# A change to a kernel

A Trainium2 kernel in raw Bass. Each change is traced through the code before it is run; then its result is given, and at the end why.

## The inputs

From the reference program:

~~~python
kernel_name = 'mk_cond_resid_d2_seqx_r4_0b37c4'
~~~

The reference program's inputs, by name, type and shape:

~~~text
x: float32 [8, 256, 256]
cond_1024: float32 [8, 256]
L0_cond_weight: float32 [256, 256]
L1_cond_Wxz: float32 [256, 256]
L1_cond_bxz: float32 [256]
L1_cond_Whz: float32 [256, 256]
L1_cond_bhz: float32 [256]
L1_cond_Wxr: float32 [256, 256]
L1_cond_bxr: float32 [256]
L1_cond_Whr: float32 [256, 256]
L1_cond_bhr: float32 [256]
L1_cond_Wxh: float32 [256, 256]
L1_cond_bxh: float32 [256]
L1_cond_Whh: float32 [256, 256]
L1_cond_bhh: float32 [256]
L1_cond_Whq: float32 [256, 256]
L1_cond_bhq: float32 [256]
~~~

## The kernel

This version passes the check below.

~~~python
import concourse.bass as bass
from concourse import mybir
from contextlib import ExitStack
def modulated_linear_then_gru(
    nc: bass.Bass,
    x_cm: bass.AP,
    cond_cm: bass.AP,
    w_mod_cm: bass.AP,
    w_in_cm: bass.AP,
    w_rec_cm: bass.AP,
    w_out_cm: bass.AP,
    gate_bias: bass.AP,
    out_bias: bass.AP,
    out: bass.AP,
):
    fp32 = mybir.dt.float32
    bf16 = mybir.dt.bfloat16
    ALU = mybir.AluOpType
    ACT = mybir.ActivationFunctionType
    P = 128
    KC = x_cm.shape[1]
    C = P * KC
    B = cond_cm.shape[2]
    T = x_cm.shape[2] // B
    BLOCK = 16
    BC = BLOCK * B
    BODY = 2 * BLOCK
    ITERS = T // BODY
    NB = T // BLOCK
    GROUPS = 4
    GC = T * B // GROUPS
    PARTS = 3
    R, Z, G = 0, 1, 2
    EPS = 1e-8
    SCALE = float(C) ** -0.5
    ctx = ExitStack()
    with ctx:
        def sb(name, shape, dt=fp32):
            return ctx.enter_context(nc.sbuf_tensor(name, shape, dt))
        def pb(name):
            return ctx.enter_context(nc.psum_tensor(name, [P, 512], fp32))
        def sem(name):
            return ctx.enter_context(nc.semaphore(name))
        x = sb("x", [P, KC, T * B])
        x1 = sb("x1", [P, KC, (1 + NB + 1) * BC])
        cond = sb("cond", [P, KC, B])
        w_mod = sb("w_mod", [P, KC, C])
        w_in = sb("w_in", [P, 3, KC, C])
        w_rec = sb("w_rec", [P, 3, KC, C])
        w_rest = sb("w_rest", [P, 3, KC, C])
        w_part = [sb(f"w_part{i}", [P, 3, KC, C], bf16) for i in range(PARTS)]
        w_out = sb("w_out", [P, KC, C])
        bq = sb("bq", [P, KC])
        bias = sb("bias", [96, 3, C])
        bias_hi = sb("bias_hi", [96, 3, C], bf16)
        bias_rest = sb("bias_rest", [96, 3, C])
        bias_mid = sb("bias_mid", [96, 3, C], bf16)
        bias_rest2 = sb("bias_rest2", [96, 3, C])
        bias_parts = sb("bias_parts", [96, 3, C], bf16)
        ones = sb("ones", [96, BC], bf16)
        ys = sb("ys", [P, KC, B])
        ys_sq = sb("ys_sq", [P, KC, B])
        w_mod_sq = sb("w_mod_sq", [P, KC, C])
        d_sq = sb("d_sq", [P, KC, B])
        minus_half = sb("minus_half", [P, KC, B])
        d = sb("d", [P, KC, B])
        xs = sb("xs", [P, KC, T, B])
        lin = sb("lin", [P, KC, T, B])
        PART = 3 * B
        hidden = sb("hidden", [P, KC, BODY, PARTS * PART])
        r_hidden = sb("r_hidden", [P, KC, PARTS, B])
        r_gate = sb("r_gate", [P, KC, B])
        z_sum = sb("z_sum", [P, KC, B])
        z_pre = sb("z_pre", [P, KC, B])
        scan_mul = sb("scan_mul", [P, KC, PART])
        result = sb("result", [P, 2, KC, BC])
        hidden_bf = hidden[:, :, :, :].bitcast(bf16)
        r_hidden_bf = r_hidden[:, :, :, :].rearrange("p k g b -> p k (g b)").bitcast(bf16)
        every_chunk = slice(0, KC)
        def h_word(k, slot, part=0):
            return hidden[:, k, slot, PART * part + 2:PART * (part + 1):3]
        def h_parts(k, slot, lo, hi):
            return hidden_bf[:, k, slot, 2 * PART * lo + 5:2 * PART * hi:6]
        def rh_parts(k, lo, hi):
            return r_hidden_bf[:, k, 2 * B * lo + 1:2 * B * hi:2]
        chunk_bank = [[pb(f"chunk_bank{p}{k}") for k in range(KC)] for p in range(2)]
        z_bank = [pb(f"z_bank{p}") for p in range(2)]
        z_rec_bank = pb("z_rec_bank")
        y_bank = pb("y_bank")
        lin_bank = [chunk_bank[1], [z_bank[1], y_bank]]
        def pre(parity, gate, m, lo, hi):
            if gate == Z:
                return z_bank[parity][:, m * BC + lo * B:m * BC + hi * B]
            at = 0 if gate == R else BC
            return chunk_bank[parity][m][:, at + lo * B:at + hi * B]
        ld_cond, ld_wmod, ld_bias, ld_bq = sem("ld_cond"), sem("ld_wmod"), sem("ld_bias"), sem("ld_bq")
        ld_x = [sem(f"ld_x{i}") for i in range(GROUPS)]
        ld_win, ld_wrec, ld_wout = sem("ld_win"), sem("ld_wrec"), sem("ld_wout")
        dve_step = sem("dve_step")
        ys_ready = sem("ys_ready")
        wsq_ready = sem("wsq_ready")
        dsq_ready = sem("dsq_ready")
        d_sq_ready = sem("d_sq_ready")
        exponent_ready = sem("exponent_ready")
        d_ready = sem("d_ready")
        bias_ready = sem("bias_ready")
        part_ready = sem("part_ready")
        rest_ready = sem("rest_ready")
        xs_ready = sem("xs_ready")
        linp_ready = sem("linp_ready")
        lin_ready = sem("lin_ready")
        x1_ready = sem("x1_ready")
        y_ready = sem("y_ready")
        res_ready = sem("res_ready")
        stored = [sem(f"stored{q}") for q in range(2)]
        pre_r = [sem(f"pre_r{k}") for k in range(KC)]
        rec_z = sem("rec_z")
        pre_g = [sem(f"pre_g{k}") for k in range(KC)]
        r_ready = [sem(f"r_ready{k}") for k in range(KC)]
        g_ready = [sem(f"g_ready{k}") for k in range(KC)]
        rh_ready = [sem(f"rh_ready{k}") for k in range(KC)]
        rh_rest = sem("rh_rest")
        rh_rest2 = sem("rh_rest2")
        z_summed = sem("z_summed")
        pre_z = sem("pre_z")
        h_ready = [sem(f"h_ready{k}") for k in range(KC)]
        h_rest = [sem(f"h_rest{k}") for k in range(KC)]
        h_rest2 = sem("h_rest2")
        block = ctx.enter_context(nc.Block())
        @block.sync
        def _(sp):
            sp.dma_start(cond[:, :, :], cond_cm).then_inc(ld_cond, 16)
            for q in range(2):
                sp.sem_inc(stored[q], 16)
            sp.dma_start(x[:, :, 0:GC], x_cm[:, :, 0:GC]).then_inc(ld_x[0], 16)
            sp.dma_start(w_rec[:, :, :, :], w_rec_cm).then_inc(ld_wrec, 16)
            for i in range(1, GROUPS):
                at = slice(i * GC, (i + 1) * GC)
                sp.dma_start(x[:, :, at], x_cm[:, :, at]).then_inc(ld_x[i], 16)
            sp.dma_start(w_out[:, :, :], w_out_cm).then_inc(ld_wout, 16)
            def store(n, parity):
                sp.wait_ge(res_ready, (n + 1) * KC)
                sp.dma_start(out[:, :, bass.ds(n * BC, BC)], result[:, 1 - parity, :, :]
                             ).then_inc(stored[1 - parity], 16)
            with sp.Fori(0, ITERS) as it:
                for p in range(2):
                    store(it * 2 + p, p)
            store(NB, 0)
            sp.wait_ge(stored[0], 16 + 16 * ITERS)
            sp.wait_ge(stored[1], 16 + 16 * (ITERS + 1))
        @block.gpsimd
        def _(pool):
            nc.gpsimd.memset(minus_half[:, :, :], -0.5).then_inc(exponent_ready, 1)
            nc.gpsimd.memset(x1[:, :, 0:BC], 0.0)
            nc.gpsimd.memset(x1[:, :, (1 + NB) * BC:], 0.0).then_inc(x1_ready, 1)
            pool.wait_ge(exponent_ready, 1)
            pool.wait_ge(d_sq_ready, 1)
            nc.gpsimd.tensor_tensor(d[:, :, :], d_sq[:, :, :], minus_half[:, :, :], ALU.pow).then_inc(d_ready, 1)
            for i in range(GROUPS):
                pool.wait_ge(lin_ready, i + 1)
                for k in range(KC):
                    add = nc.gpsimd.tensor_tensor(
                        x1[:, k, BC + i * GC:BC + (i + 1) * GC],
                        lin[:, k, :, :].rearrange("p t b -> p (t b)")[:, i * GC:(i + 1) * GC],
                        x[:, k, i * GC:(i + 1) * GC], ALU.add)
                add.then_inc(x1_ready, 1)
        @block.scalar
        def _(act):
            act.dma_start(w_mod[:, :, :], w_mod_cm).then_inc(ld_wmod, 16)
            act.dma_start(bias[:, :, :], gate_bias).then_inc(ld_bias, 16)
            act.dma_start(w_in[:, :, :, :], w_in_cm).then_inc(ld_win, 16)
            act.dma_start(bq[:, :], out_bias).then_inc(ld_bq, 16)
            act.wait_ge(ld_wrec, 16)
            nc.scalar.activation(w_part[0][:, :, :, :], w_rec[:, :, :, :], ACT.Copy).then_inc(part_ready, 1)
            act.wait_ge(rest_ready, 1)
            nc.scalar.activation(w_part[1][:, :, :, :], w_rest[:, :, :, :], ACT.Copy).then_inc(part_ready, 1)
            with act.Fori(0, ITERS) as it:
                for s in range(BODY):
                    t = it * BODY + s
                    p, j = s // BLOCK, s % BLOCK
                    for k in range(KC):
                        act.wait_ge(pre_r[k], t + 1)
                        nc.scalar.activation(r_gate[:, k, :], pre(p, R, k, j, j + 1),
                                             ACT.Sigmoid).then_inc(r_ready[k], 1)
                    act.wait_ge(pre_z, t + 1)
                    nc.scalar.activation(scan_mul[:, :, 2::3], z_pre[:, :, :], ACT.Sigmoid, scale=-1.0)
                    for k in range(KC):
                        act.wait_ge(pre_g[k], t + 1)
                        nc.scalar.activation(hidden[:, k, (s - 1) % BODY, 3:3 + PART:3], pre(p, G, k, j, j + 1),
                                             ACT.Tanh).then_inc(g_ready[k], 1)
        @block.vector
        def _(dve):
            done = [0]
            def own(ins):
                done[0] += 1
                ins.then_inc(dve_step, 1)
                dve.wait_ge(dve_step, done[0])
            def split_h(slot, t1):
                for k in range(KC):
                    dve.wait_ge(h_ready[k], t1)
                    nc.vector.tensor_tensor(h_word(k, slot, 1), h_word(k, slot), h_parts(k, slot, 0, 1), ALU.subtract
                                            ).then_inc(h_rest[k], 1)
                dve.wait_ge(h_rest[1], t1)
                nc.vector.tensor_tensor(h_word(every_chunk, slot, 2), h_word(every_chunk, slot, 1),
                                        h_parts(every_chunk, slot, 1, 2), ALU.subtract).then_inc(h_rest2, 1)
                nc.vector.tensor_copy(hidden[:, :, slot, 4:4 + PART:3], h_word(every_chunk, slot))
            dve.wait_ge(ld_cond, 16)
            own(nc.vector.tensor_scalar(ys[:, :, :], cond[:, :, :], SCALE, None, ALU.mult))
            nc.vector.tensor_tensor(ys_sq[:, :, :], ys[:, :, :], ys[:, :, :], ALU.mult).then_inc(ys_ready, 1)
            dve.wait_ge(ld_wmod, 16)
            nc.vector.tensor_tensor(w_mod_sq[:, :, :], w_mod[:, :, :], w_mod[:, :, :], ALU.mult).then_inc(wsq_ready, 1)
            def scale_x(i):
                dve.wait_ge(ld_x[i], 16)
                steps = slice(i * T // GROUPS, (i + 1) * T // GROUPS)
                for k in range(KC):
                    mul = nc.vector.tensor_tensor(
                        xs[:, k, steps, :], x[:, k, i * GC:(i + 1) * GC].rearrange("p (t b) -> p t b", b=B),
                        ys[:, k, :].unsqueeze(1).to_broadcast([P, T // GROUPS, B]), ALU.mult)
                mul.then_inc(xs_ready, 1)
            def modulate(i):
                dve.wait_ge(linp_ready, i + 1)
                steps = slice(i * T // GROUPS, (i + 1) * T // GROUPS)
                for k in range(KC):
                    mul = nc.vector.tensor_tensor(
                        lin[:, k, steps, :], lin_bank[i % 2][k][:, :].rearrange("p (t b) -> p t b", b=B),
                        d[:, k, :].unsqueeze(1).to_broadcast([P, T // GROUPS, B]), ALU.mult)
                mul.then_inc(lin_ready, 1)
            scale_x(0)
            own(nc.vector.memset(hidden[:, :, :, :], 0.0))
            for k in range(KC):
                nc.vector.tensor_copy(h_word(k, BODY - 1), cond[:, k, :]).then_inc(h_ready[k], 1)
            dve.wait_ge(dsq_ready, 1)
            nc.vector.tensor_scalar(d_sq[:, :, :], z_rec_bank[:, 0:KC * B].rearrange("p (k b) -> p k b", k=KC),
                                    EPS, None, ALU.add).then_inc(d_sq_ready, 1)
            split_h(BODY - 1, 1)
            own(nc.vector.memset(scan_mul[:, :, :], 0.0))
            own(nc.vector.memset(scan_mul[:, :, 1::3], -1.0))
            own(nc.vector.memset(ones[:, :], 1.0))
            for i in range(1, GROUPS):
                scale_x(i)
                if i == 1:
                    dve.wait_ge(d_ready, 1)
                modulate(i - 1)
                if i == 1:
                    dve.wait_ge(ld_bias, 16)
                    own(nc.vector.tensor_copy(bias_hi[:, :, :], bias[:, :, :]))
                    own(nc.vector.tensor_tensor(bias_rest[:, :, :], bias[:, :, :], bias_hi[:, :, :], ALU.subtract))
                    own(nc.vector.tensor_copy(bias_mid[:, :, :], bias_rest[:, :, :]))
                    own(nc.vector.tensor_tensor(bias_rest2[:, :, :], bias_rest[:, :, :], bias_mid[:, :, :],
                                                ALU.subtract))
                    nc.vector.tensor_copy(bias_parts[0:32, :, :], bias_hi[0:32, :, :])
                    nc.vector.tensor_copy(bias_parts[32:64, :, :], bias_mid[32:64, :, :])
                    nc.vector.tensor_copy(bias_parts[64:96, :, :], bias_rest2[64:96, :, :]).then_inc(bias_ready, 1)
                if i == 2:
                    dve.wait_ge(part_ready, 1)
                    nc.vector.tensor_tensor(w_rest[:, :, :, :], w_rec[:, :, :, :], w_part[0][:, :, :, :],
                                            ALU.subtract).then_inc(rest_ready, 1)
            modulate(GROUPS - 1)
            dve.wait_ge(part_ready, 2)
            nc.vector.tensor_tensor(w_part[2][:, :, :, :], w_rest[:, :, :, :], w_part[1][:, :, :, :],
                                    ALU.subtract).then_inc(rest_ready, 1)
            dve.wait_ge(ld_bq, 16)
            def finish(it, n, parity, k):
                if k == 0:
                    dve.wait_ge(stored[1 - parity], it * 16 + 16)
                nc.vector.scalar_tensor_tensor(
                    out=result[:, 1 - parity, k, :], in0=y_bank[:, k * BC:(k + 1) * BC], scalar=bq[:, k:k + 1],
                    in1=x1[:, k, bass.ds(n * BC, BC)], op0=ALU.add, op1=ALU.add).then_inc(res_ready, 1)
            with dve.Fori(0, ITERS) as it:
                for s in range(BODY):
                    t = it * BODY + s
                    p, j = s // BLOCK, s % BLOCK
                    n = it * 2 + p
                    before = (s - 1) % BODY
                    for k in range(KC):
                        dve.wait_ge(r_ready[k], t + 1)
                        nc.vector.tensor_tensor(r_hidden[:, k, 0, :], r_gate[:, k, :], h_word(k, before),
                                                ALU.mult).then_inc(rh_ready[k], 1)
                    dve.wait_ge(rh_ready[1], t + 1)
                    nc.vector.tensor_tensor(r_hidden[:, :, 1, :], r_hidden[:, :, 0, :],
                                            r_hidden_bf[:, :, 1:2 * B:2], ALU.subtract).then_inc(rh_rest, 1)
                    dve.wait_ge(rec_z, t + 1)
                    nc.vector.tensor_reduce(
                        z_sum[:, :, :],
                        z_rec_bank[:, 0:KC * PARTS * B].rearrange("p (m g b) -> p m b g", m=KC, g=PARTS),
                        axis=mybir.AxisListType.X, op=ALU.add).then_inc(z_summed, 1)
                    dve.wait_ge(rh_rest, t + 1)
                    nc.vector.tensor_tensor(r_hidden[:, :, 2, :], r_hidden[:, :, 1, :],
                                            r_hidden_bf[:, :, 2 * B + 1:4 * B:2], ALU.subtract).then_inc(rh_rest2, 1)
                    dve.wait_ge(z_summed, t + 1)
                    nc.vector.tensor_tensor(
                        z_pre[:, :, :], z_sum[:, :, :],
                        z_bank[p][:, 0:KC * BC].rearrange("p (m c) -> p m c", m=KC)[:, :, j * B:(j + 1) * B],
                        ALU.add).then_inc(pre_z, 1)
                    if j in (8, 9):
                        if j == 8:
                            dve.wait_ge(y_ready, n + 1)
                        finish(it, n, p, j - 8)
                    for k in range(KC):
                        dve.wait_ge(g_ready[k], t + 1)
                        nc.vector.tensor_tensor_scan(hidden[:, k, s, 0:PART], scan_mul[:, k, :],
                                                     hidden[:, k, before, 2:2 + PART], 0.0, ALU.mult, ALU.add
                                                     ).then_inc(h_ready[k], 1)
                    split_h(s, t + 2)
            dve.wait_ge(y_ready, NB + 1)
            for k in range(KC):
                finish(ITERS, NB, 0, k)
        @block.tensor
        def _(pe):
            def product(cols, w, m, moving, first):
                for k in range(KC):
                    mm = nc.tensor.matmul(cols, w[:, k, m * P:(m + 1) * P], moving(k),
                                          start=(first and k == 0), stop=True, skip_group_check=True)
                return mm
            def in_tile(n, parity, gate, m, k):
                first = k == 0 and (gate == R or (gate == Z and m == 0))
                return nc.tensor.matmul(pre(parity, gate, m, 0, BLOCK), w_in[:, gate, k, m * P:(m + 1) * P],
                                        x1[:, k, bass.ds((n + 1) * BC, BC)],
                                        start=first, stop=True, skip_group_check=True)
            def in_bias(parity, gate, m):
                return nc.tensor.matmul(pre(parity, gate, m, 0, BLOCK), bias_parts[:, gate, m * P:(m + 1) * P],
                                        ones[:, :], start=False, stop=True, skip_group_check=True)
            def out_tile(parity, m, k):
                return nc.tensor.matmul(y_bank[:, m * BC:(m + 1) * BC], w_out[:, k, m * P:(m + 1) * P],
                                        h_word(k, slice(parity * BLOCK, (parity + 1) * BLOCK)),
                                        start=(m == 0 and k == 0), stop=True, skip_group_check=True)
            def rec(cols, gate, m, k, wp, moving, first=False):
                return nc.tensor.matmul(cols, w_part[wp][:, gate, k, m * P:(m + 1) * P], moving,
                                        start=first, stop=True, skip_group_check=True)
            pe.wait_ge(ys_ready, 1)
            pe.wait_ge(wsq_ready, 1)
            for m in range(KC):
                mm = product(z_rec_bank[:, m * B:(m + 1) * B], w_mod_sq, m, lambda k: ys_sq[:, k, :], m == 0)
            mm.then_inc(dsq_ready, 1)
            pe.wait_ge(ld_wmod, 16)
            for i in range(GROUPS):
                pe.wait_ge(xs_ready, i + 1)
                if i >= 2:
                    pe.wait_ge(lin_ready, i - 1)
                for m in range(KC):
                    mm = product(lin_bank[i % 2][m][:, :], w_mod, m,
                                 lambda k: xs[:, k, i * T // GROUPS:(i + 1) * T // GROUPS, :]
                                 .rearrange("p t b -> p (t b)"), True)
                mm.then_inc(linp_ready, 1)
                if i == 1:
                    pe.wait_ge(ld_win, 16)
                    pe.wait_ge(bias_ready, 1)
                    pe.wait_ge(x1_ready, 2)
                    for gate in (R, Z, G):
                        for m in range(KC):
                            for k in range(KC):
                                in_tile(0, 0, gate, m, k)
                            in_bias(0, gate, m)
            pe.wait_ge(lin_ready, GROUPS)
            pe.wait_ge(x1_ready, 1 + GROUPS)
            pe.wait_ge(part_ready, 2)
            pe.wait_ge(rest_ready, 2)
            pe.wait_ge(ld_wout, 16)
            OUT_AT = {1: (0, 0), 2: (0, 1), 3: (1, 0), 4: (1, 1)}
            IN_AT = {j: c for j, c in zip((0, 5, 6, 7, 8, 9, 10, 11, 12, 13, 14, 15),
                                          [(g, m, k) for g in (R, Z, G) for m in range(KC) for k in range(KC)])}
            FIRST_PART = ((0, 0), (1, 0), (0, 1), (1, 1))
            with pe.Fori(0, ITERS) as it:
                for s in range(BODY):
                    t = it * BODY + s
                    p, j = s // BLOCK, s % BLOCK
                    n = it * 2 + p
                    before = (s - 1) % BODY
                    for k, m in FIRST_PART:
                        if m == 0:
                            pe.wait_ge(h_ready[k], t + 1)
                        for wp in range(PARTS):
                            rec(pre(p, R, m, j, j + 1), R, m, k, wp, h_parts(k, before, 0, 1))
                    for k in range(KC):
                        pe.wait_ge(h_rest[k], t + 1)
                        for m in range(KC):
                            for wp in range(2):
                                rec(pre(p, R, m, j, j + 1), R, m, k, wp, h_parts(k, before, 1, 2))
                    pe.wait_ge(h_rest2, t + 1)
                    for m in range(KC):
                        for k in range(KC):
                            mm = rec(pre(p, R, m, j, j + 1), R, m, k, 0, h_parts(k, before, 2, 3))
                        mm.then_inc(pre_r[m], 1)
                    for m in range(KC):
                        for k in range(KC):
                            for wp in range(3):
                                mm = rec(z_rec_bank[:, m * PARTS * B:(m + 1) * PARTS * B], Z, m, k, wp,
                                         h_parts(k, before, 0, PARTS), m == 0 and k == 0 and wp == 0)
                    mm.then_inc(rec_z, 1)
                    for k, m in FIRST_PART:
                        if m == 0:
                            pe.wait_ge(rh_ready[k], t + 1)
                        for wp in range(PARTS):
                            rec(pre(p, G, m, j, j + 1), G, m, k, wp, rh_parts(k, 0, 1))
                    pe.wait_ge(rh_rest, t + 1)
                    for m in range(KC):
                        for k in range(KC):
                            for wp in range(2):
                                rec(pre(p, G, m, j, j + 1), G, m, k, wp, rh_parts(k, 1, 2))
                    pe.wait_ge(rh_rest2, t + 1)
                    for m in range(KC):
                        for k in range(KC):
                            mm = rec(pre(p, G, m, j, j + 1), G, m, k, 0, rh_parts(k, 2, 3))
                        mm.then_inc(pre_g[m], 1)
                    if j in OUT_AT:
                        m, k = OUT_AT[j]
                        if m == 0 and k == 0 and p == 1:
                            pe.wait_ge(res_ready, n * KC)
                        mm = out_tile(1 - p, m, k)
                        if m == KC - 1 and k == KC - 1:
                            mm.then_inc(y_ready, 1)
                    if j in IN_AT:
                        gate, m, k = IN_AT[j]
                        in_tile(n + 1, 1 - p, gate, m, k)
                        if k == KC - 1:
                            in_bias(1 - p, gate, m)
            for k in range(KC):
                pe.wait_ge(h_ready[k], T + 1)
            pe.wait_ge(res_ready, KC * NB)
            for m in range(KC):
                for k in range(KC):
                    mm = out_tile(1, m, k)
            mm.then_inc(y_ready, 1)
def kernel(**inputs):
    import numpy as np
    import concourse.bacc as bacc
    from concourse.bass_utils import run_bass_kernel_spmd
    def channel_major(a):
        return np.ascontiguousarray(np.asarray(a).T.reshape(-1, 128, a.shape[0]).transpose(1, 0, 2))
    x = np.asarray(inputs["x"])
    nb, nt, nch = x.shape
    w = {g: (inputs[f"L1_cond_Wx{g}"], inputs[f"L1_cond_Wh{g}"]) for g in "rzh"}
    bias = np.zeros((96, 3, nch), x.dtype)
    for i, g in enumerate("rzh"):
        for row in (0, 32, 64):
            bias[row, i] = inputs[f"L1_cond_bx{g}"]
            bias[row + 1, i] = inputs[f"L1_cond_bh{g}"]
    arrays = {
        "x_cm": channel_major(x.transpose(1, 0, 2).reshape(nt * nb, nch)),
        "cond_cm": channel_major(inputs["cond_1024"]),
        "w_mod_cm": channel_major(np.asarray(inputs["L0_cond_weight"]).T),
        "w_in_cm": np.ascontiguousarray(np.stack([channel_major(w[g][0]) for g in "rzh"], 1)),
        "w_rec_cm": np.ascontiguousarray(np.stack([channel_major(w[g][1]) for g in "rzh"], 1)),
        "w_out_cm": channel_major(inputs["L1_cond_Whq"]),
        "gate_bias": bias,
        "out_bias": np.ascontiguousarray(np.asarray(inputs["L1_cond_bhq"]).reshape(-1, 128).T),
    }
    nc = bacc.Bacc("TRN2", target_bir_lowering=False, num_devices=1)
    args = [nc.dram_tensor(k, a.shape, mybir.dt.from_np(a.dtype), kind="ExternalInput").ap() for k, a in arrays.items()]
    out = nc.dram_tensor("out_cm", (128, nch // 128, (nt + 16) * nb), mybir.dt.from_np(x.dtype), kind="ExternalOutput").ap()
    modulated_linear_then_gru(nc, *args, out)
    got = run_bass_kernel_spmd(nc, [arrays], core_ids=[0]).results[0]["out_cm"]
    return np.ascontiguousarray(got[:, :, 16 * nb:].reshape(128, nch // 128, nt, nb).transpose(3, 2, 1, 0).reshape(nb, nt, nch))
~~~

## The check

Each version is built for the chip and then run in the instruction-level simulator with its race detector on. The run must end, and the outputs must be finite and agree with the reference within bounds. A version can fail by a data race, a semaphore race, a deadlock, NaN or inf, wrong values, a read of memory that it has not written, or a refusal by the build. The simulator fills memory that was never written with NaN and refuses most reads of bytes that still belong to an earlier tile.

## Change 1, to the kernel above

~~~diff
--- before.py
+++ after.py
@@ -366,20 +366,20 @@
                     p, j = s // BLOCK, s % BLOCK
                     n = it * 2 + p
                     before = (s - 1) % BODY
-                    for k, m in FIRST_PART:
-                        if m == 0:
-                            pe.wait_ge(h_ready[k], t + 1)
-                        for wp in range(PARTS):
-                            rec(pre(p, R, m, j, j + 1), R, m, k, wp, h_parts(k, before, 0, 1))
+                    for k in range(KC):
+                        pe.wait_ge(h_ready[k], t + 1)
+                        for m in range(KC):
+                            rec(pre(p, R, m, j, j + 1), R, m, k, 2, h_parts(k, before, 0, 1))
                     for k in range(KC):
                         pe.wait_ge(h_rest[k], t + 1)
                         for m in range(KC):
-                            for wp in range(2):
-                                rec(pre(p, R, m, j, j + 1), R, m, k, wp, h_parts(k, before, 1, 2))
+                            for g in range(2):
+                                rec(pre(p, R, m, j, j + 1), R, m, k, 1, h_parts(k, before, g, g + 1))
                     pe.wait_ge(h_rest2, t + 1)
                     for m in range(KC):
                         for k in range(KC):
-                            mm = rec(pre(p, R, m, j, j + 1), R, m, k, 0, h_parts(k, before, 2, 3))
+                            for g in range(3):
+                                mm = rec(pre(p, R, m, j, j + 1), R, m, k, 0, h_parts(k, before, g, g + 1))
                         mm.then_inc(pre_r[m], 1)
                     for m in range(KC):
                         for k in range(KC):
@@ -387,20 +387,20 @@
                                 mm = rec(z_rec_bank[:, m * PARTS * B:(m + 1) * PARTS * B], Z, m, k, wp,
                                          h_parts(k, before, 0, PARTS), m == 0 and k == 0 and wp == 0)
                     mm.then_inc(rec_z, 1)
-                    for k, m in FIRST_PART:
-                        if m == 0:
-                            pe.wait_ge(rh_ready[k], t + 1)
-                        for wp in range(PARTS):
-                            rec(pre(p, G, m, j, j + 1), G, m, k, wp, rh_parts(k, 0, 1))
+                    for k in range(KC):
+                        pe.wait_ge(rh_ready[k], t + 1)
+                        for m in range(KC):
+                            rec(pre(p, G, m, j, j + 1), G, m, k, 2, rh_parts(k, 0, 1))
                     pe.wait_ge(rh_rest, t + 1)
                     for m in range(KC):
                         for k in range(KC):
-                            for wp in range(2):
-                                rec(pre(p, G, m, j, j + 1), G, m, k, wp, rh_parts(k, 1, 2))
+                            for g in range(2):
+                                rec(pre(p, G, m, j, j + 1), G, m, k, 1, rh_parts(k, g, g + 1))
                     pe.wait_ge(rh_rest2, t + 1)
                     for m in range(KC):
                         for k in range(KC):
-                            mm = rec(pre(p, G, m, j, j + 1), G, m, k, 0, rh_parts(k, 2, 3))
+                            for g in range(3):
+                                mm = rec(pre(p, G, m, j, j + 1), G, m, k, 0, rh_parts(k, g, g + 1))
                         mm.then_inc(pre_g[m], 1)
                     if j in OUT_AT:
                         m, k = OUT_AT[j]
~~~

### Trace

1. Hunks, in order.
   - Hunk 1a, R first pass: `FIRST_PART` order with three weight parts becomes k outer, m inner, weight part 2 on h part 0. It touches `chunk_bank[p][0]`, `chunk_bank[p][1]` and `h_ready[k]`.
   - Hunk 1b, R second pass after `h_rest[k]`: weight part 1 on h parts 0 and 1.
   - Hunk 1c, R third pass after `h_rest2`: weight part 0 on h parts 0, 1, 2; `pre_r[m]` still fires on the last matmul of each m.
   - Hunk 2a, G first pass: k outer, m inner, weight part 2 on rh part 0, after `rh_ready[k]`.
   - Hunk 2b, G second pass after `rh_rest`: weight part 1 on rh parts 0 and 1.
   - Hunk 2c, G third pass after `rh_rest2`: weight part 0 on rh parts 0, 1, 2; `pre_g[m]` is on the last matmul of each m.

2. Is the set of products kept? Before, as (weight part, h part): (0,0),(1,0),(2,0),(0,1),(1,1),(0,2) for each k and m. After: (2,0); (1,0),(1,1); (0,0),(0,1),(0,2). The same six pairs appear, 24 matmuls per gate per step with KC = 2. Only the fp32 addition order differs, small terms first. Values are equivalent.

3. Does the accumulation still start properly? All R and G `rec` calls use `first=False`. They add onto columns that `in_tile` and `in_bias` wrote, with `start` on the R tile at k == 0 of each chunk bank. No start flag moves, so the written bits stay as before.

4. Are the moving operands ready? Part 0 of h for chunk k is written by the scan that increments `h_ready[k]`, or by the first `tensor_copy` for t = 0. It is read after `pe.wait_ge(h_ready[k], t + 1)`. Part 1 is read after `h_rest[k]`, and part 2 after `h_rest2`. In 1b the g = 0 read needs only the earlier wait. In 1c all three waits have passed. For G, part 0 follows `rh_ready[k]`, part 1 `rh_rest`, and part 2 `rh_rest2`. Slices `h_parts(k, before, g, g + 1)` yield B bf16 elements at index 2·PART·g + 5, step 6; these shapes were already used. Operands are legal.

5. Are part 0 bytes overwritten while the later reads run? `r_hidden[:, k, 0, :]` is rewritten at t+1 after `r_ready[k]` reaches t+2, which needs `pre_r[k]` from a PE matmul issued after all G matmuls of t. The Trainium skill states that matmuls start and complete in program order, so the longer read window is covered. For `hidden`, tanh writes words 3, 6, ..., and the DVE copy writes words 4, 7, ...; part 0 occupies words 2, 5, .... The Z matmuls already read part 0 later than any R matmul does.

6. Now the bank ownership of each first pass. `pre(parity, R, m, ...)` and `pre(parity, G, m, ...)` both lie in `chunk_bank[parity][m]`, R at column 0 and G at column BC. ACT reads R of bank m in the sigmoid for k = m, and G of bank m in the tanh for k = m. The question is which wait lets PE write bank 1 after ACT's read of bank 1.

7. Old G order at t = 0, p = 0: (k,m) = (0,0) waits `rh_ready[0]` >= 1, (1,0) waits `rh_ready[1]` >= 1, then (0,1),(1,1). Bank 1 was first written after `rh_ready[1]`, whose DVE multiply waits `r_ready[1]`, incremented by the sigmoid that reads `chunk_bank[0][1]`. That chain closed the bank.

8. New G order at t = 0: k = 0 waits `rh_ready[0]` >= 1, then m = 0 writes `chunk_bank[0][0]` and m = 1 writes `chunk_bank[0][1]`, columns BC to BC+B, before `rh_ready[1]` is waited. What does `rh_ready[0]` = 1 prove? The DVE multiply for k = 0 waited `r_ready[0]` only. ACT's sigmoid for k = 1, reading `pre(0, R, 1, 0, 1)` from `chunk_bank[0][1]`, comes after the sigmoid for k = 0 on ACT, so `r_ready[0]` says nothing of it.

9. Could another wait on PE close it? Between `pre_r[1]` and this matmul PE has only the Z matmuls, with no wait, then `rh_ready[0]`. Those 12 matmuls take some time, but time is not an order. No semaphore orders ACT's read of bank 1 before PE's write of bank 1.

10. The same question for R at s = 1, t = 1, p = 0. PE waits `h_ready[0]` >= 2, then at m = 1 writes `chunk_bank[0][1]`, column B. `h_ready[0]` = 2 comes from the scan for k = 0, which waited `g_ready[0]` >= 1. The tanh for k = 1 reads `chunk_bank[0][1]` at column BC and increments `g_ready[1]`, which only the scan for k = 1 waits on, after the scan for k = 0. Old order had (1,0) waiting `h_ready[1]` first. Now that order is gone. Here no PE work fills the gap, so real overlap is likely too. The middle trip s = 17 does the same on `chunk_bank[1][1]`, and s = 31 likewise. At s = 0 and s = 16 the parity switches, so the R case is absent there, but the G case persists at every step.

11. Do differing columns save it? The Trainium skill says that two engines on one bank and quadrant collide whatever the address, with a TensorE write against a ScalarE read included, and that PSUM must be guarded by bank. All 128 partitions are used, so all quadrants overlap. The conflict stands.

12. Can bank 0 suffer likewise? At G, bank 0 is written after `rh_ready[0]`, which implies the sigmoid for k = 0 finished. At R, `h_ready[0]` implies the tanh for k = 0 finished. Bank 0 is closed. `pre_r[0]` and `pre_g[0]` fire with only bank 1 work left in the gate, so ACT's read of bank 0 is free of PE.

13. Deadlock: wait values and increment counts are unchanged, and `rh_ready[1]` and `h_ready[1]` are produced without needing the moved matmuls. None arises.

14. Weighing: values, operands and counts hold. The swapped loop nest writes bank 1 after only chunk 0's semaphore, while ACT may still read bank 1. It is first met in the G pass at t = 0, and again in the R pass at t = 1. The forecast is an unordered PSUM bank access between PE and ACT, reported as a data race.

Verdict before the run: it fails with a data race (chance of passing: 8 in 100).

### Result

The version failed with a data race.

~~~text
PsumBankConflict: PSUM bank conflict (core 0): PE WRITE(chunk_bank01) and the earlier Activation READ(chunk_bank01) both use PSUM bank 1, partitions 0-31, and nothing orders them: the earlier instruction is Activation instruction #8 and engine PE is only synchronized with Activation instructions through #7.
Prior Instruction I-136 : ACT Activation wait:S[pre_r1]>=R[Activation_tmp_131] out=[dt.float32@r_gate_set+8:[[16, 128], [1, 8]]] in=[dt.float32@chunk_bank01_set:[[512, 128], [1, 8]], 0, 1, 0] func=ActivationFunctionType.Sigmoid  update:S[r_ready1]++1
Current Instruction I-1552 :  PE Matmult out=[dt.float32@chunk_bank01_set+128:[[512, 128], [1, 8]]] in=[dt.bfloat16@r_hidden_set+1:[[96, 128], [2, 8]], dt.bfloat16@w_part2_set+1152:[[1536, 128], [1, 128]]] start_tensor_calc=False stop_tensor_calc=True tile_size=(128, 128) tile_position=(0, 0) 
~~~

## Trying a fix

Step 8 found this: I-136, Activation #8, is the k = 1 sigmoid; I-1552 writes `chunk_bank01` at column 128 (BC), knowing Activation only through #7. Step 10 gives the R twin. Each bank-1 write needs its chunk-1 wait first; `FIRST_PART` order supplies it in both passes.

~~~diff
--- before.py
+++ after.py
@@ -367,8 +367,8 @@
                     n = it * 2 + p
                     before = (s - 1) % BODY
-                    for k in range(KC):
-                        pe.wait_ge(h_ready[k], t + 1)
-                        for m in range(KC):
-                            rec(pre(p, R, m, j, j + 1), R, m, k, 2, h_parts(k, before, 0, 1))
+                    for k, m in FIRST_PART:
+                        if m == 0:
+                            pe.wait_ge(h_ready[k], t + 1)
+                        rec(pre(p, R, m, j, j + 1), R, m, k, 2, h_parts(k, before, 0, 1))
                     for k in range(KC):
                         pe.wait_ge(h_rest[k], t + 1)
@@ -388,8 +388,8 @@
                                          h_parts(k, before, 0, PARTS), m == 0 and k == 0 and wp == 0)
                     mm.then_inc(rec_z, 1)
-                    for k in range(KC):
-                        pe.wait_ge(rh_ready[k], t + 1)
-                        for m in range(KC):
-                            rec(pre(p, G, m, j, j + 1), G, m, k, 2, rh_parts(k, 0, 1))
+                    for k, m in FIRST_PART:
+                        if m == 0:
+                            pe.wait_ge(rh_ready[k], t + 1)
+                        rec(pre(p, G, m, j, j + 1), G, m, k, 2, rh_parts(k, 0, 1))
                     pe.wait_ge(rh_rest, t + 1)
                     for m in range(KC):
~~~

`FIRST_PART` puts (1,0), with the wait for chunk 1, before (0,1). `rh_ready[1]` then implies the k = 1 sigmoid is done, and `h_ready[1]` the k = 1 tanh, so bank 1 is free. Wait values, increments and the six products stay. The remaining risk is a fault hidden by the first one, in the longer reads of part 0 or in the changed addition order; steps 2 and 5 make both unlikely. Chance of passing: 95 in 100.

The patched version passed the check.

The run confirms that both hunks together remove the reported fault and bring out no other in the simulator; the patched version was not run on a chip. The R hunk was not run alone, so its need rests on step 10. The patch cures the fault: bank 1's first product in each pass now follows the wait for chunk 1. It gives up only issuing the (0, 1) product ahead of that wait; the small-terms-first grouping stays.

## Why change 1 failed

The deciding rule, from the Trainium skill on PSUM, is that two engines on one bank and quadrant must be ordered, whatever the columns. Before the change, the place of (1, 0) ahead of (0, 1) in `FIRST_PART` supplied that order. The skill reports a collision error and mostly wrong read data for a TensorE write overlapping a ScalarE read. Whether the two would overlap here was not measured on a chip.

The trace in hindsight. The forecast was right. Step 8 decided it, with step 9 ruling out any other wait. Step 9 is short by one matmul in "only the Z matmuls": after `rh_ready[0]` PE also issues the G product of bank 0, m = 0, before the write of bank 1. It carries no wait, so the finding stands.

Step 10 is false in "Here no PE work fills the gap": every j from 0 to 15 is in `OUT_AT` or `IN_AT`, so at least one out or in matmul is issued. At s = 0 it is `in_tile(n + 1, 1 - p, R, 0, 0)`. It carries no wait on ACT's tanh for k = 1, so the finding stands.

The second site, R at t = 1, follows from the code, but no message names it. The patched version does not have it, since `h_ready[1]` is waited before bank 1 is written.

To carry over. When a loop nest over chunks and output banks is reordered, check, for the first PE write to a bank in each pass, which wait already issued proves that the other engine's last access to the same bank and quadrant is complete, even where the columns differ and the operand itself is ready.
